# GpSimd row-gather schedule: smaller first burst, faster later rate, and spacing work between unpaced gathers

A Trainium2 kernel in raw Bass, reviewed for correctness before it was run.

## The reference

~~~python
import numpy as np
import jax
import jax.numpy as jnp
def _softmax(x, axis=-1):
    return jax.nn.softmax(x, axis=axis)
def _gelu(x):
    return jax.nn.gelu(x, approximate=True)
def _silu(x):
    return jax.nn.silu(x)
def _sigmoid(x):
    return jax.nn.sigmoid(x)
def _layernorm(x, axis=-1, eps=1e-05):
    m = jnp.mean(x, axis=axis, keepdims=True)
    v = jnp.var(x, axis=axis, keepdims=True)
    return (x - m) / jnp.sqrt(v + eps)
def _scatter_add(tgt, idx, src, axis=0):
    return tgt.at[idx].add(src)
def _segment_sum(src, seg, n):
    return jax.ops.segment_sum(src, seg, n)
kernel_name = 'mk_gnn_preln_d1_gnn_r64_054b67'
def setup_inputs(seed: int=0):
    np.random.seed(seed)
    _w = jnp.asarray
    def _rec_inputs():
        import jax
        import jax.numpy as jnp
        _gk = jax.random.key(seed)
        x = -0.0005207 + 1.001 * jax.random.normal(jax.random.fold_in(_gk, 1), (100000, 128), jnp.float32)
        src = jax.random.randint(jax.random.fold_in(_gk, 2), (25000,), 0, 100000, jnp.int32)
        dst = jnp.minimum((100000 * jax.random.uniform(jax.random.fold_in(_gk, 3), (25000,)) ** 2.0).astype(jnp.int32), 99999)
        _o = jnp.argsort(dst, stable=True)
        src = src[_o]
        dst = dst[_o]
        edge_type_50 = jax.random.randint(jax.random.fold_in(_gk, 12), (25000,), 0, 50, jnp.int32)
        return (x, src, dst, edge_type_50)
    x, src, dst, edge_type_50 = _rec_inputs()
    def _L0_gnn_setup():
        import jax, jax.numpy as jnp
        import numpy as np
        N_ENT = 256
        N_REL = 50
        D = 128
        B = 4
        E = 4096
        key = jax.random.key(seed)
        k1, k2, k3, k4, k5, k6 = jax.random.split(key, 6)
        x = jax.random.normal(k1, (N_ENT, D), dtype=jnp.float32)
        bases = jax.random.normal(k2, (B, D, D), dtype=jnp.float32) * 0.05
        comps = jax.random.normal(k3, (N_REL, B), dtype=jnp.float32)
        alpha = jax.random.normal(k4, (N_REL, 1), dtype=jnp.float32)
        edge_index = jax.random.randint(k5, (2, E), 0, N_ENT, dtype=jnp.int64)
        edge_type = jax.random.randint(k6, (E,), 0, N_REL, dtype=jnp.int64)
        return {'x': x, 'bases': bases, 'comps': comps, 'alpha': alpha, 'edge_index': edge_index, 'edge_type': edge_type}
    _L0_gnn_all = _L0_gnn_setup()
    _L0_gnn_in = {k: v for k, v in _L0_gnn_all.items() if k in ('bases', 'comps', 'alpha')}
    del _L0_gnn_all
    return {'x': x, 'src': src, 'dst': dst, 'edge_type_50': edge_type_50, 'L0_gnn_bases': _L0_gnn_in['bases'], 'L0_gnn_comps': _L0_gnn_in['comps'], 'L0_gnn_alpha': _L0_gnn_in['alpha']}
def reference(x, src, dst, edge_type_50, L0_gnn_bases, L0_gnn_comps, L0_gnn_alpha):
    import jax
    import jax.numpy as jnp
    def _L0_gnn_ref(x, bases, comps, alpha, edge_index, edge_type):
        import jax, jax.numpy as jnp
        import numpy as np
        N_ENT = 256
        N_REL = 50
        D = 128
        B = 4
        E = 4096
        n = x.shape[0]
        row, col = (edge_index[0], edge_index[1])
        ones = jnp.ones(row.shape, x.dtype)
        deg = jax.ops.segment_sum(ones, row, num_segments=n)
        deg_inv = jnp.where(deg > 0, jax.lax.rsqrt(jnp.maximum(deg, 1.0)), 0.0)
        norm = deg_inv[row] * deg_inv[col]
        h_j = x[col]
        c_e = comps[edge_type]
        hj_b = c_e[:, :, None] * h_j[:, None, :]
        msg = jnp.einsum('ebd,bdf->ef', hj_b, bases)
        msg = msg * alpha[edge_type] * norm[:, None]
        out = jax.ops.segment_sum(msg, row, num_segments=n)
        return out
    edge_index = jnp.stack([src, dst])
    h = jnp.maximum(_layernorm(x, axis=-1), 0.0)
    x = x + _L0_gnn_ref(h, L0_gnn_bases, L0_gnn_comps, L0_gnn_alpha, edge_index, edge_type_50)
    return x
_drawn_inputs = setup_inputs
def setup_inputs(seed=0):
    import zlib
    import numpy as np
    out = dict(_drawn_inputs(seed))
    spreads = {}
    factors = {}
    for name, (base, spread) in spreads.items():
        noise = np.random.default_rng([zlib.crc32(name.encode()), seed]).standard_normal(out[name].shape)
        drawn = base * np.exp(spread * noise) if base else spread * noise
        out[name] = jnp.asarray(drawn.astype(out[name].dtype))
    for name, factor in factors.items():
        out[name] = (out[name] * factor).astype(out[name].dtype)
    return out
~~~

## The kernel before

This version passed the check below.

~~~python
from contextlib import ExitStack
import concourse.bass as bass
from concourse import mybir
ALU = mybir.AluOpType
ACT = mybir.ActivationFunctionType
F32 = mybir.dt.float32
F16 = mybir.dt.float16
BF16 = mybir.dt.bfloat16
I32 = mybir.dt.int32
I16 = mybir.dt.int16
P = 128
GROUP = 4
EPS = 1e-5
def padded_rows(nodes):
    return -(-(nodes + GROUP * P + 1) // P) * P
def build(nc, x, src, dst, edge_type, bases, comps, alpha, out):
    N, D = x.shape
    E = src.shape[0]
    R, B = comps.shape
    TILES = -(-E // P)
    GROUPS = TILES // GROUP
    HALF = TILES // 2
    W = GROUP * P
    assert D == P and TILES == GROUPS * GROUP and TILES == 2 * HALF and HALF <= P
    LAST_ROWS = E // P - HALF
    LAST_EDGES = E % P
    SPARE = N
    PAD_NODE = N + GROUP * P
    LO = 198
    CHUNKS = 4
    assert CHUNKS * P * LO > PAD_NODE
    ONE = 1024
    assert E + ONE < 0x7C00
    BANK = 512
    SPLITS = 3
    LEAD = 8
    FIRST_LOOK = 3
    NORM_GROUPS = 7
    NORM_AT = (0, 3, *range(NORM_GROUPS, GROUPS + 1, NORM_GROUPS))
    NORMS = len(NORM_AT) - 1
    BATCH = 7
    BATCHES = TILES // BATCH
    assert NORM_AT[-1] == GROUPS and NORM_AT[1] <= FIRST_LOOK and BATCHES * BATCH == TILES
    NT = NORM_GROUPS * GROUP
    TYPE_TILES = 14
    TYPE_PARTS = TILES // TYPE_TILES
    TW = TYPE_TILES * P
    EDGE_RING = 4
    HOT_RING = 6
    TYPE_RING = 4
    SAME_RING = 3 * BATCH
    PART_RING = 7
    ACC_RING = 6
    def look_until(step):
        return min(GROUPS, step + LEAD + 1, FIRST_LOOK + 2 * (step + 1))
    def looks_at(step, j):
        a, b = (GROUP * look_until(s) for s in (step - 1, step))
        return list(range(a + (b - a) * j // GROUP, a + (b - a) * (j + 1) // GROUP))
    SUM_STEP, SUM_RATE = 3, 5
    HIST_GATHERS, FIRST_GATHERS = 56, 128
    def gathers_until(t):
        return min(TILES, FIRST_GATHERS + t // 2)
    def sums_until(step):
        return min(TILES, GROUP * max(0, step), max(0, step - SUM_STEP + 1) * SUM_RATE)
    def same_until(step):
        return min(TILES, max(0, (step - SUM_STEP + 2) * SUM_RATE + BATCH), sums_until(step + 1) + BATCH)
    STATS_BEFORE = 14
    def types_before(g):
        return min(TYPE_PARTS, max(0, g + 1))
    def stats_until(step):
        return min(STATS_BEFORE + 2 * (step + 1), gathers_until(sums_until(step - 1)) // GROUP)
    def sums_at(step, j):
        a, b = sums_until(step - 1), sums_until(step)
        return list(range(a + (b - a) * j // GROUP, a + (b - a) * (j + 1) // GROUP))
    COPIES = 50
    COPY_ROWS = N // COPIES
    COPY_RING = 2
    assert COPIES * COPY_ROWS == N and COPIES % COPY_RING == 0
    rows16_dram = nc.dram_tensor("edge_rows", (3, TILES * P), F16, kind="Internal").ap()
    src32_dram = nc.dram_tensor("src_rows", (TILES * P,), I32, kind="Internal").ap()
    with ExitStack() as ctx:
        def sb(name, shape, dt=F32):
            return ctx.enter_context(nc.sbuf_tensor(name, shape, dt))
        def sem(name):
            return ctx.enter_context(nc.semaphore(name))
        rows = sb("rows", [P, TILES * D])
        hot_words = (CHUNKS * P + LO) // 2
        early = CHUNKS * P + 16 * P + 2 * P + HOT_RING * hot_words + TYPE_RING * TW // 2 + TW
        EARLY_TILE = TILES - -(-early // D)
        at = [EARLY_TILE * D]
        def part(size, dt=F32):
            a = rows[:, at[0]:at[0] + size]
            at[0] += size
            return a if dt == F32 else a.bitcast(dt)
        iota_i = part(CHUNKS * P, I32)
        table_i = part(6 * P, I32)[0:HALF, :].rearrange("t (k p) -> t k p", p=P)
        table_f = part(4 * P)[0:HALF, :].rearrange("t (k p) -> t k p", p=P)
        table_hi = part(4 * P, I32)[0:HALF, :].rearrange("t (k p) -> t k p", p=P)
        table_row = part(3 * P, F16)[0:HALF, :].rearrange("t (k p) -> t k p", p=P)
        hots = part(HOT_RING * hot_words, F16).rearrange("p (b n) -> p b n", b=HOT_RING)
        type_row = part(TYPE_RING * TW // 2, F16).rearrange("p (b e) -> p b e", b=TYPE_RING)
        type_hot = part(TW, BF16).rearrange("p (b e) -> p b e", b=2)
        assert at[0] <= TILES * D
        def row(t):
            return rows[:, t * D:(t + 1) * D]
        dst_i = sb("dst_i", [P, TILES], I32)
        src_f = sb("src_f", [P, TILES])
        dst_f = sb("dst_f", [P, TILES])
        split_i = sb("split_i", [P, 2, TILES], I32)
        src_hi = sb("src_hi", [P, TILES])
        dst_hi = sb("dst_hi", [P, TILES])
        lo = sb("lo", [P, 2, TILES])
        iota_h = sb("iota_h", [P, CHUNKS * P], F16)
        ident = sb("ident", [P, P])
        later = sb("later", [P, 2 * P])
        chunk_i = sb("chunk_i", [P, CHUNKS], I32)
        chunk_id = sb("chunk_id", [P, CHUNKS])
        spare_i = sb("spare_i", [P, GROUP], I32)
        spare = sb("spare", [P, TILES])
        src_less_spare = sb("src_less_spare", [P, TILES])
        comps_sb = sb("comps_sb", [R, B])
        alpha_sb = sb("alpha_sb", [R, 1])
        comps_rest = sb("comps_rest", [R, B])
        comps_split = sb("comps_split", [R, SPLITS * B], BF16)
        coef_parts = sb("coef_parts", [P, TILES, SPLITS * B])
        coef_sum = sb("coef_sum", [P, NT, B])
        coef = sb("coef", [P, TILES, B])
        bases_sb = sb("bases_sb", [D, B, D])
        table_bits = sb("table_bits", [P, CHUNKS * LO], I16)
        table = table_bits[:].bitcast(F16)
        edge_row = sb("edge_row", [P, EDGE_RING, 2, W], F16)
        turned_hot = sb("turned_hot", [P, 2, CHUNKS, 2 * W], F16)
        masked = sb("masked", [P, 4, LO])
        picked = sb("picked", [P, 2, TILES])
        picked_bits = sb("picked_bits", [P, 2, NT], F16)
        degree = sb("degree", [P, 2, NT])
        has_degree = sb("has_degree", [P, NT])
        variance = sb("variance", [P, NT])
        norm_in = sb("norm_in", [P, 2, NT])
        norm_root = sb("norm_root", [P, NT])
        norm = sb("norm", [P, 2, NT])
        scratch = sb("scratch", [P, 2, GROUP, D])
        row_sum = sb("row_sum", [P, TILES])
        less_mean = sb("less_mean", [P, TILES])
        squares = sb("squares", [P, TILES])
        h = sb("h", [P, 2, GROUP, D])
        h_turned = sb("h_turned", [P, 2, GROUP, P])
        part_sum = sb("part_sum", [P, PART_RING, D])
        src_row = sb("src_row", [P, 2, (BATCH + 1) * P], I32)
        same = sb("same", [P, SAME_RING, 2 * P])
        copies = sb("copies", [P, TILES])
        kept = sb("kept", [P, 2, BATCH])
        is_last = sb("is_last", [P, 2, BATCH])
        carried = sb("carried", [P, 2, BATCH])
        sum_scale = sb("sum_scale", [P, TILES])
        scatter_idx = sb("scatter_idx", [P, TILES], I32)
        acc = sb("acc", [P, ACC_RING, D])
        pst = ctx.enter_context(nc.psum_tensor("pst", [P, 8, BANK], F32))
        LOOK, TURNED, SUMS, PRODUCT = 0, 2, 3, 4
        HIST = PRODUCT
        padded = sem("padded")
        tables_loaded = sem("tables_loaded")
        weights_loaded = sem("weights_loaded")
        spare_filled = sem("spare_filled")
        copied = [sem(f"copied{b}") for b in range(COPY_RING)]
        iota_ready = sem("iota_ready")
        ident_cleared = sem("ident_cleared")
        ident_ready = sem("ident_ready")
        dve_step = sem("dve_step")
        table_float = sem("table_float")
        table_turned = sem("table_turned")
        row_table_ready = sem("row_table_ready")
        rows_stored = sem("rows_stored")
        idx_ready = sem("idx_ready")
        type_row_loaded = [sem(f"type_row_loaded{b}") for b in range(TYPE_RING)]
        edge_row_loaded = [sem(f"edge_row_loaded{r}") for r in range(EDGE_RING)]
        src_row_loaded = [sem(f"src_row_loaded{b}") for b in range(2)]
        hot_ready = sem("hot_ready")
        hot_used = sem("hot_used")
        split_ready = sem("split_ready")
        type_hot_ready = sem("type_hot_ready")
        coef_ps = sem("coef_ps")
        coef_kept = sem("coef_kept")
        table_ready = sem("table_ready")
        turned_hot_ready = sem("turned_hot_ready")
        look_ps = sem("look_ps")
        picked_ready = sem("picked_ready")
        row_gathered = [sem(f"row_gathered{g}") for g in range(GROUPS)]
        row_summed = sem("row_summed")
        mean_ready = sem("mean_ready")
        row_squared = sem("row_squared")
        root_in = sem("root_in")
        root_done = sem("root_done")
        norm_ready = sem("norm_ready")
        h_ready = sem("h_ready")
        h_turned_ps = sem("h_turned_ps")
        h_turned_ready = sem("h_turned_ready")
        product_ready = sem("product_ready")
        first_part = sem("first_part")
        second_part = sem("second_part")
        third_part = sem("third_part")
        message_ready = sem("message_ready")
        same_ready = sem("same_ready")
        scatter_ready = sem("scatter_ready")
        sums_ps = sem("sums_ps")
        acc_ready = sem("acc_ready")
        scattered = [sem(f"scattered{b}") for b in range(2)]
        def load_types(engine, i):
            if i >= TYPE_RING:
                engine.wait_ge(type_hot_ready, i - TYPE_RING + 1)
            engine.dma_start(type_row[0:R, i % TYPE_RING, :],
                             rows16_dram[2, i * TW:(i + 1) * TW].rearrange("(o e) -> o e", o=1)
                             .to_broadcast([R, TW])).then_inc(type_row_loaded[i % TYPE_RING], 16)
        def load_edge_row(engine, g):
            if g >= EDGE_RING:
                engine.wait_ge(turned_hot_ready, g - EDGE_RING + 1)
            engine.dma_start(edge_row[:, g % EDGE_RING, :, :],
                             rows16_dram[0:2, g * W:(g + 1) * W].rearrange("(o k) e -> o k e", o=1)
                             .to_broadcast([P, 2, W])).then_inc(edge_row_loaded[g % EDGE_RING], 16)
        def load_src_row(engine, i):
            if i >= 2:
                engine.wait_ge(same_ready, BATCH * (i - 1))
            n = min(BATCH + 1, TILES - i * BATCH) * P
            engine.dma_start(src_row[:, i % 2, 0:n],
                             src32_dram[i * BATCH * P:i * BATCH * P + n].rearrange("(o e) -> o e", o=1)
                             .to_broadcast([P, n])).then_inc(src_row_loaded[i % 2], 16)
        block = ctx.enter_context(nc.Block())
        @block.sync
        def _(sp):
            def load_table(slot, array):
                sp.dma_start(table_i[:, slot, :], array[0:HALF * P].rearrange("(t p) -> t p", p=P)) \
                    .then_inc(tables_loaded, 16)
                full = (HALF + LAST_ROWS) * P
                sp.dma_start(table_i[0:LAST_ROWS, slot + 1, :],
                             array[HALF * P:full].rearrange("(t p) -> t p", p=P)).then_inc(tables_loaded, 16)
                sp.dma_start(table_i[LAST_ROWS:LAST_ROWS + 1, slot + 1, 0:LAST_EDGES],
                             array[full:E].rearrange("(t p) -> t p", t=1)).then_inc(tables_loaded, 16)
            sp.wait_ge(padded, 3)
            load_table(0, dst)
            load_table(2, src)
            load_table(4, edge_type)
            sp.dma_start(comps_sb[:], comps).then_inc(weights_loaded, 16)
            sp.dma_start(alpha_sb[:], alpha).then_inc(weights_loaded, 16)
            sp.dma_start(bases_sb[:], bases.rearrange("b d f -> d b f")).then_inc(weights_loaded, 16)
            extra = out.shape[0] - N
            sp.dma_start(out[N:N + extra, :], x[0:extra, :]).then_inc(spare_filled, 16)
            def copy(i):
                if i >= COPY_RING:
                    sp.wait_ge(copied[i % COPY_RING], 16 * (i // COPY_RING))
                a = i * COPY_ROWS
                flat_out, flat_x = (y[a:a + COPY_ROWS, :].rearrange("r d -> (r d)") for y in (out, x))
                sp.dma_start(flat_out.rearrange("(q e) -> q e", q=32), flat_x.rearrange("(q e) -> q e", q=32)) \
                    .then_inc(copied[i % COPY_RING], 16)
            copy(0)
            sp.wait_ge(row_table_ready, 2)
            for k in range(3):
                sp.dma_start(rows16_dram[k, :].rearrange("(h t p) -> t h p", h=2, p=P),
                             table_row[:, 2 * k:2 * k + 2, :]).then_inc(rows_stored, 16)
            sp.dma_start(src32_dram.rearrange("(h t p) -> t h p", h=2, p=P), table_i[:, 2:4, :]) \
                .then_inc(rows_stored, 16)
            sp.wait_ge(rows_stored, 16 * 4)
            for i in range(TYPE_RING):
                load_types(sp, i)
            for g in range(EDGE_RING):
                load_edge_row(sp, g)
            for i in range(2):
                load_src_row(sp, i)
            for i in range(1, COPIES):
                copy(i)
            sp.wait_ge(spare_filled, 16)
            for b in range(COPY_RING):
                sp.wait_ge(copied[b], 16 * (COPIES // COPY_RING))
            for b in range(2):
                sp.wait_ge(scattered[b], 16 * HALF)
        @block.gpsimd
        def _(pool):
            pool.iota(iota_i[:], [[1, CHUNKS * P]], base=0, channel_multiplier=0).then_inc(iota_ready, 1)
            pool.iota(chunk_i[:], [[P, CHUNKS]], base=0, channel_multiplier=1).then_inc(iota_ready, 1)
            pool.iota(spare_i[:], [[P, GROUP]], base=SPARE, channel_multiplier=1).then_inc(iota_ready, 1)
            pool.memset(ident[:], 0.0).then_inc(ident_cleared, 1)
            pool.memset(later[:, 0:P], 1.0).then_inc(ident_cleared, 1)
            pool.memset(later[:, P:2 * P], 1.0 / ONE).then_inc(ident_ready, 1)
            pool.wait_ge(ident_cleared, 2)
            pool.affine_select(out=ident[:], in_=ident[:], compare_op=ALU.not_equal, fill=1.0, base=0,
                               pattern=[[-1, P]], channel_multiplier=1).then_inc(ident_ready, 1)
            pool.affine_select(out=later[:, 0:P], in_=later[:, 0:P], compare_op=ALU.is_ge, fill=0.0, base=0,
                               pattern=[[1, P]], channel_multiplier=-1).then_inc(ident_ready, 1)
            def pace(t):
                if 0 < t < HIST_GATHERS:
                    pool.wait_ge(hot_used, t * TILES // HIST_GATHERS)
            def gather(t):
                g = t // GROUP
                pace(t)
                if t == EARLY_TILE:
                    pool.wait_ge(hot_used, TILES)
                    pool.wait_ge(coef_ps, TYPE_PARTS)
                    pool.wait_ge(rows_stored, 16 * 4)
                pool.indirect_dma_start(row(t), None, x,
                                        bass.IndirectOffsetOnAxis(ap=dst_i[:, t:t + 1], axis=0)) \
                    .then_inc(row_gathered[g], 16)
            pool.wait_ge(idx_ready, 1)
            for t in range(FIRST_GATHERS):
                gather(t)
            gathered = FIRST_GATHERS
            pool.wait_ge(spare_filled, 16)
            for b in range(COPY_RING):
                pool.wait_ge(copied[b], 16 * (COPIES // COPY_RING))
            for t in range(TILES):
                for u in range(gathered, gathers_until(t)):
                    gather(u)
                gathered = gathers_until(t)
                if t % BATCH == 0:
                    pool.wait_ge(scatter_ready, t // BATCH + 1)
                if t >= 2:
                    pool.wait_ge(scattered[t % 2], 16 * (t // 2))
                pool.wait_ge(acc_ready, t + 1)
                pool.indirect_dma_start(out, bass.IndirectOffsetOnAxis(ap=scatter_idx[:, t:t + 1], axis=0),
                                        acc[:, t % ACC_RING, :], None, compute_op=ALU.add) \
                    .then_inc(scattered[t % 2], 16)
        @block.vector
        def _(dve):
            steps = [0]
            def step(ins):
                steps[0] += 1
                ins.then_inc(dve_step, 1)
                dve.wait_ge(dve_step, steps[0])
            dve.memset(table_i[:, 1, :], 0).then_inc(padded, 1)
            dve.memset(table_i[:, 3, :], PAD_NODE).then_inc(padded, 1)
            dve.memset(table_i[:, 5, :], 0).then_inc(padded, 1)
            dve.wait_ge(iota_ready, 3)
            dve.tensor_copy(iota_h[:], iota_i[:])
            dve.tensor_copy(chunk_id[:], chunk_i[:])
            step(dve.tensor_copy(spare[:].rearrange("p (q j) -> p q j", j=GROUP),
                                 spare_i[:].rearrange("p (q j) -> p q j", q=1).to_broadcast([P, GROUPS, GROUP])))
            hi_scale, hi_bias = 1.0 / LO, 0.5 / LO - 0.5
            dve.wait_ge(tables_loaded, 16 * 9)
            step(dve.tensor_copy(table_f[:], table_i[:, 0:4, :]))
            dve.nop().then_inc(table_float, 1)
            step(dve.tensor_scalar(table_hi[:], table_f[:], hi_scale, hi_bias, ALU.mult, ALU.add))
            dve.tensor_copy(table_row[:, 0:4, :], table_hi[:]).then_inc(row_table_ready, 1)
            dve.tensor_copy(table_row[:, 4:6, :], table_i[:, 4:6, :]).then_inc(row_table_ready, 1)
            dve.wait_ge(table_turned, 1)
            turned = pst[:, LOOK, 0:4 * HALF].rearrange("p (k t) -> p k t", k=4)
            dve.tensor_copy(dst_i[:].rearrange("p (k t) -> p k t", k=2), turned[:, 0:2, :]).then_inc(idx_ready, 1)
            dve.tensor_copy(dst_f[:].rearrange("p (k t) -> p k t", k=2), turned[:, 0:2, :])
            step(dve.tensor_copy(src_f[:].rearrange("p (k t) -> p k t", k=2), turned[:, 2:4, :]))
            dve.tensor_scalar(split_i[:, 0, :], dst_f[:], hi_scale, hi_bias, ALU.mult, ALU.add)
            step(dve.tensor_scalar(split_i[:, 1, :], src_f[:], hi_scale, hi_bias, ALU.mult, ALU.add))
            dve.tensor_copy(dst_hi[:], split_i[:, 0, :])
            step(dve.tensor_copy(src_hi[:], split_i[:, 1, :]))
            dve.scalar_tensor_tensor(out=lo[:, 0, :], in0=dst_hi[:], scalar=-float(LO), in1=dst_f[:],
                                     op0=ALU.mult, op1=ALU.add)
            dve.tensor_tensor(src_less_spare[:], src_f[:], spare[:], ALU.subtract)
            step(dve.scalar_tensor_tensor(out=lo[:, 1, :], in0=src_hi[:], scalar=-float(LO), in1=src_f[:],
                                          op0=ALU.mult, op1=ALU.add))
            dve.wait_ge(weights_loaded, 16 * 3)
            step(dve.tensor_scalar(comps_rest[:], comps_sb[:], alpha_sb[:, 0:1], None, ALU.mult))
            for k in range(SPLITS):
                part_k = comps_split[:, k * B:(k + 1) * B]
                step(dve.tensor_copy(part_k, comps_rest[:]))
                if k < SPLITS - 1:
                    step(dve.tensor_tensor(comps_rest[:], comps_rest[:], part_k, ALU.subtract))
            dve.nop().then_inc(split_ready, 1)
            def type_hots(i):
                dve.wait_ge(type_row_loaded[i % TYPE_RING], 16 * (i // TYPE_RING + 1))
                if i >= 2:
                    dve.wait_ge(coef_ps, i - 1)
                dve.tensor_scalar(type_hot[0:R, i % 2, :], type_row[0:R, i % TYPE_RING, :], chunk_id[0:R, 0:1], None,
                                  ALU.is_equal).then_inc(type_hot_ready, 1)
            for t in range(TILES):
                if t >= HOT_RING:
                    dve.wait_ge(hot_used, t - HOT_RING + 1)
                b = t % HOT_RING
                dve.tensor_scalar(hots[:, b, 0:CHUNKS * P], iota_h[:], src_hi[:, t:t + 1], None, ALU.is_equal)
                dve.tensor_scalar(hots[:, b, CHUNKS * P:], iota_h[:, 0:LO], lo[:, 1, t:t + 1], None,
                                  ALU.is_equal).then_inc(hot_ready, 1)
                if t % TYPE_TILES == TYPE_TILES - 1:
                    type_hots(t // TYPE_TILES)
            dve.wait_ge(hot_used, TILES)
            for c in range(CHUNKS):
                dve.tensor_scalar(table_bits[:, c * LO:(c + 1) * LO], pst[:, HIST + c, 0:LO], float(ONE), None,
                                  ALU.add).then_inc(table_ready, 1)
            def turned_hots(g):
                dve.wait_ge(edge_row_loaded[g % EDGE_RING], 16 * (g // EDGE_RING + 1))
                if g >= 2:
                    dve.wait_ge(look_ps, GROUP * (g - 1))
                hi = edge_row[:, g % EDGE_RING, :, :].rearrange("p k e -> p (k e)")
                for c in range(CHUNKS):
                    last = dve.tensor_scalar(turned_hot[:, g % 2, c, :], hi, chunk_id[:, c:c + 1], None, ALU.is_equal)
                last.then_inc(turned_hot_ready, 1)
            def pick(t):
                dve.wait_ge(look_ps, t + 1)
                for k in range(2):
                    last = dve.scalar_tensor_tensor(out=masked[:, 2 * (t % 2) + k, :], in0=iota_h[:, 0:LO],
                                                    scalar=lo[:, k, t:t + 1],
                                                    in1=pst[:, LOOK + t % 2, k * LO:(k + 1) * LO],
                                                    op0=ALU.is_equal, op1=ALU.mult, accum_out=picked[:, k, t:t + 1])
                last.then_inc(picked_ready, 1)
            def norms_in(n):
                t = slice(NORM_AT[n] * GROUP, NORM_AT[n + 1] * GROUP)
                u = slice(0, t.stop - t.start)
                bits = picked_bits[:].bitcast(I16)
                dve.wait_ge(picked_ready, t.stop)
                dve.wait_ge(row_squared, NORM_AT[n + 1])
                dve.tensor_scalar(variance[:, u], squares[:, t], 1.0 / D, EPS, ALU.mult, ALU.add)
                step(dve.tensor_copy(picked_bits[:, :, u], picked[:, :, t]))
                dve.tensor_scalar(has_degree[:, u], bits[:, 0, u], float(ONE), 1.0, ALU.subtract, ALU.min)
                step(dve.tensor_scalar(degree[:, :, u], bits[:, :, u], float(ONE), 1.0, ALU.subtract, ALU.max))
                step(dve.tensor_tensor(norm_in[:, 0, u], degree[:, 0, u], degree[:, 1, u], ALU.mult))
                dve.tensor_tensor(norm_in[:, 1, u], norm_in[:, 0, u], variance[:, u], ALU.mult).then_inc(root_in, 1)
            def norms_out(n):
                t = slice(NORM_AT[n] * GROUP, NORM_AT[n + 1] * GROUP)
                u = slice(0, t.stop - t.start)
                parts = coef_parts[:, t, :]
                if n == 0:
                    dve.wait_ge(coef_kept, TYPE_PARTS)
                step(dve.tensor_tensor(coef_sum[:, u, :], parts[:, :, 0:B], parts[:, :, B:2 * B], ALU.add))
                step(dve.tensor_tensor(coef_sum[:, u, :], coef_sum[:, u, :], parts[:, :, 2 * B:3 * B], ALU.add))
                dve.wait_ge(root_done, n + 1)
                step(dve.reciprocal(norm[:, 0, u], norm_root[:, u]))
                step(dve.tensor_tensor(norm[:, 1, u], norm[:, 0, u], has_degree[:, u], ALU.mult))
                dve.tensor_tensor(coef[:, t, :], coef_sum[:, u, :],
                                  norm[:, 1, u].rearrange("p (t o) -> p t o", o=1).to_broadcast([P, u.stop, B]),
                                  ALU.mult).then_inc(norm_ready, 1)
            def combine(pair):
                def add(t, term, before, after, to):
                    dve.wait_ge(before, t + 1)
                    dve.scalar_tensor_tensor(out=to, in0=pst[:, PRODUCT + t % 4, term * D:(term + 1) * D],
                                             scalar=coef[:, t, term:term + 1], in1=part_sum[:, t % PART_RING, :],
                                             op0=ALU.mult, op1=ALU.add).then_inc(after, 1)
                for t in pair:
                    add(t, 1, first_part, second_part, part_sum[:, t % PART_RING, :])
                for t in pair:
                    add(t, 2, second_part, third_part, part_sum[:, t % PART_RING, :])
                for t in pair:
                    add(t, 3, third_part, message_ready, row(t))
            def same_src(t):
                i, j = t // BATCH, t % BATCH
                b = i % 2
                if j == 0:
                    dve.wait_ge(src_row_loaded[b], 16 * (i // 2 + 1))
                if t >= SAME_RING:
                    dve.wait_ge(sums_ps, t - SAME_RING + 2)
                w = 2 * P if t + 1 < TILES else P
                dve.scalar_tensor_tensor(out=same[:, t % SAME_RING, 0:w], in0=src_row[:, b, j * P:j * P + w],
                                         scalar=src_f[:, t:t + 1], in1=later[:, 0:w], op0=ALU.is_equal,
                                         op1=ALU.mult, accum_out=copies[:, t:t + 1]).then_inc(same_ready, 1)
                if j == BATCH - 1:
                    scatter_small(i)
            def scatter_small(i):
                b = i % 2
                t = slice(i * BATCH, (i + 1) * BATCH)
                dve.wait_ge(same_ready, (i + 1) * BATCH)
                dve.scalar_tensor_tensor(out=kept[:, b, :], in0=copies[:, t], scalar=1.0, in1=src_less_spare[:, t],
                                         op0=ALU.is_equal, op1=ALU.mult)
                dve.tensor_scalar(is_last[:, b, :], copies[:, t], 1.5, None, ALU.is_lt)
                step(dve.tensor_scalar(carried[:, b, :], copies[:, t], 1.0, float(ONE - 1), ALU.is_gt, ALU.mult))
                dve.tensor_tensor(scatter_idx[:, t], kept[:, b, :], spare[:, t], ALU.add)
                dve.scalar_tensor_tensor(out=sum_scale[:, t], in0=carried[:, b, :], scalar=1.0, in1=is_last[:, b, :],
                                         op0=ALU.add, op1=ALU.mult).then_inc(scatter_ready, 1)
            hots_done, norms_started, norms_ended = 0, 0, 0
            for g in range(FIRST_LOOK):
                while hots_done < min(g + 2, GROUPS):
                    turned_hots(hots_done)
                    hots_done += 1
                for j in range(GROUP):
                    pick(g * GROUP + j)
            norms_in(norms_started)
            norms_started += 1
            norms_out(norms_ended)
            norms_ended += 1
            for k in range(GROUPS):
                for pair in range(0, GROUP, 2):
                    combine(range(k * GROUP + pair, k * GROUP + pair + 2))
                    for j in (pair, pair + 1):
                        for t in looks_at(k, j):
                            pick(t)
                            looked = t + 1
                    if pair == 0:
                        while hots_done < min(GROUPS, looked // GROUP + 2, look_until(k) + 1):
                            turned_hots(hots_done)
                            hots_done += 1
                        if norms_ended < norms_started:
                            norms_out(norms_ended)
                            norms_ended += 1
                    a, b = same_until(k - 1), same_until(k)
                    for t in range(a + (b - a) * pair // GROUP, a + (b - a) * (pair + 2) // GROUP):
                        same_src(t)
                if norms_started < NORMS and look_until(k) >= NORM_AT[norms_started + 1]:
                    norms_in(norms_started)
                    norms_started += 1
            for t in range(same_until(GROUPS - 1), TILES):
                same_src(t)
        @block.scalar
        def _(act):
            def stats(g):
                act.wait_ge(row_gathered[g], 16 * GROUP)
                for j in range(GROUP):
                    t = g * GROUP + j
                    last = act.activation(scratch[:, 0, j, :], row(t), ACT.Copy, accum_out=row_sum[:, t:t + 1])
                last.then_inc(row_summed, 1)
                act.wait_ge(row_summed, g + 1)
                t = slice(g * GROUP, (g + 1) * GROUP)
                act.activation(less_mean[:, t], row_sum[:, t], ACT.Copy, scale=-1.0 / D).then_inc(mean_ready, 1)
                act.wait_ge(mean_ready, g + 1)
                for j in range(GROUP):
                    t = g * GROUP + j
                    last = act.activation(scratch[:, 1, j, :], row(t), ACT.Square, bias=less_mean[:, t:t + 1],
                                          accum_out=squares[:, t:t + 1])
                last.then_inc(row_squared, 1)
            def keep_coef(i):
                act.wait_ge(coef_ps, i + 1)
                n = SPLITS * B
                act.activation(coef_parts[:, i * TYPE_TILES:(i + 1) * TYPE_TILES, :].rearrange("p t b -> p (t b)"),
                               pst[:, TURNED + i % 2, 0:TYPE_TILES * n], ACT.Copy).then_inc(coef_kept, 1)
            def root(n):
                act.wait_ge(root_in, n + 1)
                u = slice(0, (NORM_AT[n + 1] - NORM_AT[n]) * GROUP)
                act.activation(norm_root[:, u], norm_in[:, 1, u], ACT.Sqrt).then_inc(root_done, 1)
            def relu(g):
                if g >= 2:
                    act.wait_ge(h_turned_ps, g - 1)
                else:
                    act.wait_ge(row_squared, g + 1)
                for j in range(GROUP):
                    t = g * GROUP + j
                    last = act.activation(h[:, g % 2, j, :], row(t), ACT.Relu, bias=less_mean[:, t:t + 1])
                last.then_inc(h_ready, 1)
            def keep_turned(g):
                act.wait_ge(h_turned_ps, g + 1)
                if g >= 2:
                    act.wait_ge(product_ready, GROUP * (g - 1))
                act.activation(h_turned[:, g % 2, :, :].rearrange("p t e -> p (t e)"), pst[:, TURNED, :], ACT.Copy) \
                    .then_inc(h_turned_ready, 1)
            def first(t):
                if t % GROUP == 0 and t // GROUP in NORM_AT:
                    act.wait_ge(norm_ready, NORM_AT.index(t // GROUP) + 1)
                act.wait_ge(product_ready, t + 1)
                if t >= PART_RING:
                    act.wait_ge(message_ready, t - PART_RING + 1)
                act.activation(part_sum[:, t % PART_RING, :], pst[:, PRODUCT + t % 4, 0:D], ACT.Copy,
                               scale=coef[:, t, 0:1]).then_inc(first_part, 1)
            def keep_sum(t):
                if t % BATCH == 0:
                    act.wait_ge(scatter_ready, t // BATCH + 1)
                act.wait_ge(sums_ps, t + 1)
                if t >= ACC_RING:
                    u = t - ACC_RING
                    act.wait_ge(scattered[u % 2], 16 * (u // 2 + 1))
                act.activation(acc[:, t % ACC_RING, :], pst[:, SUMS, 0:D], ACT.Copy, scale=sum_scale[:, t:t + 1]) \
                    .then_inc(acc_ready, 1)
            for g in range(STATS_BEFORE):
                for i in range(types_before(g - 1), types_before(g)):
                    keep_coef(i)
                    if i + TYPE_RING < TYPE_PARTS:
                        load_types(act, i + TYPE_RING)
                stats(g)
            batch, edge, rooted = 2, EDGE_RING, 1
            root(0)
            relu(0)
            relu(1)
            keep_turned(0)
            done_stats = STATS_BEFORE
            for k in range(GROUPS):
                while edge < min(GROUPS, look_until(k) + 1):
                    load_edge_row(act, edge)
                    edge += 1
                while batch < BATCHES and (batch - 1) * BATCH <= same_until(k - 1):
                    load_src_row(act, batch)
                    batch += 1
                for j in range(GROUP):
                    first(k * GROUP + j)
                    for t in sums_at(k, j):
                        keep_sum(t)
                    if j == 0 and k + 1 < GROUPS:
                        keep_turned(k + 1)
                        if rooted < NORMS and look_until(k - 1) >= NORM_AT[rooted + 1]:
                            root(rooted)
                            rooted += 1
                    if j == 1 and k + 2 < GROUPS:
                        relu(k + 2)
                for g in range(done_stats, stats_until(k)):
                    stats(g)
                done_stats = stats_until(k)
            for t in range(sums_until(GROUPS - 1), TILES):
                keep_sum(t)
        @block.tensor
        def _(pe):
            pe.wait_ge(ident_ready, 3)
            pe.wait_ge(table_float, 1)
            for k in range(4):
                last = pe.transpose(pst[:, LOOK, k * HALF:(k + 1) * HALF], table_f[:, k, :], ident[0:HALF, 0:HALF])
            last.then_inc(table_turned, 1)
            def turn_types(i):
                if i == 0:
                    pe.wait_ge(split_ready, 1)
                pe.wait_ge(type_hot_ready, i + 1)
                if i >= 2:
                    pe.wait_ge(coef_kept, i - 1)
                n = SPLITS * B
                for j in range(TYPE_TILES):
                    last = pe.matmul(pst[:, TURNED + i % 2, j * n:(j + 1) * n], type_hot[0:R, i % 2, j * P:(j + 1) * P],
                                     comps_split[:], start=True, stop=True)
                last.then_inc(coef_ps, 1)
            for t in range(TILES):
                b = t % HOT_RING
                pe.wait_ge(hot_ready, t + 1)
                for c in range(CHUNKS):
                    last = pe.matmul(pst[:, HIST + c, 0:LO], hots[:, b, c * P:(c + 1) * P], hots[:, b, CHUNKS * P:],
                                     start=(t == 0), stop=(t == TILES - 1))
                last.then_inc(hot_used, 1)
                if t % TYPE_TILES == TYPE_TILES - 1:
                    turn_types(t // TYPE_TILES)
            def look(t):
                g, j = t // GROUP, t % GROUP
                if j == 0:
                    pe.wait_ge(turned_hot_ready, g + 1)
                if t >= 2:
                    pe.wait_ge(picked_ready, t - 1)
                for k in range(2):
                    for c in range(CHUNKS):
                        last = pe.matmul(pst[:, LOOK + t % 2, k * LO:(k + 1) * LO],
                                         turned_hot[:, g % 2, c, k * W + j * P:k * W + (j + 1) * P],
                                         table[:, c * LO:(c + 1) * LO], start=(c == 0), stop=(c == CHUNKS - 1))
                last.then_inc(look_ps, 1)
            def turn(g):
                pe.wait_ge(h_ready, g + 1)
                if g >= 1:
                    pe.wait_ge(h_turned_ready, g)
                for j in range(GROUP):
                    last = pe.transpose(pst[:, TURNED, j * P:(j + 1) * P], h[:, g % 2, j, :], ident[:])
                last.then_inc(h_turned_ps, 1)
            def multiply(t):
                g, j = t // GROUP, t % GROUP
                if j == 0:
                    pe.wait_ge(h_turned_ready, g + 1)
                if t >= 4:
                    pe.wait_ge(message_ready, t - 3)
                pe.matmul(pst[:, PRODUCT + t % 4, :], h_turned[:, g % 2, j, :], bases_sb[:].rearrange("d b f -> d (b f)"),
                          start=True, stop=True).then_inc(product_ready, 1)
            def add_same(t):
                pe.wait_ge(same_ready, t + 1)
                pe.wait_ge(message_ready, t + 1)
                if t >= 1:
                    pe.wait_ge(acc_ready, t)
                last = pe.matmul(pst[:, SUMS, 0:D], same[:, t % SAME_RING, 0:P], row(t), start=True, stop=(t == 0))
                if t >= 1:
                    last = pe.matmul(pst[:, SUMS, 0:D], same[:, (t - 1) % SAME_RING, P:2 * P],
                                     acc[:, (t - 1) % ACC_RING, :], start=False, stop=True)
                last.then_inc(sums_ps, 1)
            pe.wait_ge(table_ready, CHUNKS)
            for t in range(FIRST_LOOK * GROUP):
                look(t)
            pe.wait_ge(coef_kept, TYPE_PARTS)
            pe.wait_ge(weights_loaded, 16 * 3)
            turn(0)
            for k in range(GROUPS):
                if k + 1 < GROUPS:
                    turn(k + 1)
                for j in range(GROUP):
                    multiply(k * GROUP + j)
                    todo = sums_at(k, j)
                    for t in todo[:1]:
                        add_same(t)
                    for t in looks_at(k, j):
                        look(t)
                    for t in todo[1:]:
                        add_same(t)
            for t in range(sums_until(GROUPS - 1), TILES):
                add_same(t)
_INS = ['x', 'src', 'dst', 'edge_type_50', 'L0_gnn_bases', 'L0_gnn_comps', 'L0_gnn_alpha']
def kernel(**inputs):
    import numpy as _np
    import concourse.bacc as _bacc
    from concourse import mybir as _mybir
    from concourse.bass_utils import run_bass_kernel_spmd as _run
    nc = _bacc.Bacc("TRN2", target_bir_lowering=False, num_devices=1)
    arrays, args = {}, []
    for name in _INS:
        a = _np.ascontiguousarray(inputs[name])
        arrays[f"in_{name}_dram"] = a
        args.append(nc.dram_tensor(f"in_{name}_dram", a.shape, _mybir.dt.from_np(a.dtype), kind="ExternalInput").ap())
    nodes, width = inputs["x"].shape
    args.append(nc.dram_tensor("out_dram", (padded_rows(nodes), width), _mybir.dt.float32,
                               kind="ExternalOutput").ap())
    build(nc, *args)
    r = _run(nc, [arrays], core_ids=[0])
    return r.results[0]["out_dram"][:nodes]
~~~

## The change

The change rebalances the GpSimd queue, which issues both the indirect row gathers and the accumulating scatters. The opening burst drops from 128 to 116 gathers. The remaining gathers are spread among the scatters at three per five instead of one per two, so scatters can start sooner while every row still arrives in time. Gathers 56 to 115, which the histogram no longer paces, are each preceded by a short memset of a scratch tile, so that they do not crowd the DMA queues.

~~~diff
--- before.py
+++ after.py
@@ -56,11 +56,11 @@
     def looks_at(step, j):
         a, b = (GROUP * look_until(s) for s in (step - 1, step))
         return list(range(a + (b - a) * j // GROUP, a + (b - a) * (j + 1) // GROUP))
     SUM_STEP, SUM_RATE = 3, 5
-    HIST_GATHERS, FIRST_GATHERS = 56, 128
+    HIST_GATHERS, FIRST_GATHERS = 56, 116
     def gathers_until(t):
-        return min(TILES, FIRST_GATHERS + t // 2)
+        return min(TILES, FIRST_GATHERS + 3 * t // 5)
     def sums_until(step):
         return min(TILES, GROUP * max(0, step), max(0, step - SUM_STEP + 1) * SUM_RATE)
     def same_until(step):
         return min(TILES, max(0, (step - SUM_STEP + 2) * SUM_RATE + BATCH), sums_until(step + 1) + BATCH)
@@ -154,8 +154,9 @@
         carried = sb("carried", [P, 2, BATCH])
         sum_scale = sb("sum_scale", [P, TILES])
         scatter_idx = sb("scatter_idx", [P, TILES], I32)
         acc = sb("acc", [P, ACC_RING, D])
+        beat = sb("beat", [P, 2 * D])
         pst = ctx.enter_context(nc.psum_tensor("pst", [P, 8, BANK], F32))
         LOOK, TURNED, SUMS, PRODUCT = 0, 2, 3, 4
         HIST = PRODUCT
         padded = sem("padded")
@@ -287,8 +288,10 @@
                                pattern=[[1, P]], channel_multiplier=-1).then_inc(ident_ready, 1)
             def pace(t):
                 if 0 < t < HIST_GATHERS:
                     pool.wait_ge(hot_used, t * TILES // HIST_GATHERS)
+                elif HIST_GATHERS <= t < FIRST_GATHERS:
+                    pool.memset(beat[:], 0.0)
             def gather(t):
                 g = t // GROUP
                 pace(t)
                 if t == EARLY_TILE:
~~~

## The check

The check is the build for the chip, then a run in the instruction-level simulator with its race detector on. The run must end, and the outputs must be finite and agree with the reference within bounds. The ways it can end:

A. it passes
B. a data race: two accesses to the same memory (SBUF, PSUM or DRAM) that nothing orders, a PSUM bank conflict among them
C. a semaphore race: a wait that different increments can meet, or an increment or clear that is not ordered with a wait and can change what the wait sees
D. deadlock or hang: instructions wait on each other for ever, whether the build finds the cycle, the simulator stops, or the run times out
E. NaN or inf turns up in an output or on the way
F. wrong values: finite, but they differ from the reference by more than the check allows
G. a read of memory that was never written or still holds another tile's data, or an access out of bounds
H. the build refuses the kernel: no space, an operand or instruction that the hardware rules do not allow, or a check of the builder such as low-precision accumulation
I. the chip stops the program with an error

## The review, before the run

**SBUF space (least trust).** Every `sb(...)` tensor goes into one `ExitStack` and none is freed, so the sizes add up. Bytes per partition before the change:

- `rows` 196·128·4 = 100352; `same` 21504; `turned_hot` 16384; `coef_parts` 9408.
- `edge_row` and `src_row` 8192 each; `scratch`, `h` and `h_turned` 4096 each.
- `part_sum` 3584; `masked` 3168; `coef` 3136; `acc` 3072; `bases_sb` 2048. Running total 191328.
- Thirteen [P, 196] 4-byte tensors at 784 = 10192; `split_i`, `lo` and `picked` 1568 each; `table_bits` 1584. Running total 207808.
- `iota_h`, `ident` and `later` 2560; `chunk_i`, `chunk_id` and `spare_i` 48; the comps and alpha tiles 60; `coef_sum` 448; the seven norm tiles 1120; `kept`, `is_last` and `carried` 168.

The total is 212212 bytes. The Trainium skill's "SBUF — State Buffer" page gives 224 KiB active per partition, less 16 KiB of DMA-descriptor scratch. That leaves about 208 KiB, or 212992 bytes. The earlier version therefore fitted with 780 bytes free, and with about 350 free if each tensor is rounded up to 32 bytes.

`beat = sb("beat", [P, 2 * D])` needs 2·128·4 = 1024 bytes. The sum becomes 213236, which is 244 over. `beat` is not carved from `rows` through `part(...)`, so it reuses no space. The limit must be above 192 KiB, because the old version passed. Only a limit clearly above 208 KiB would admit the new tile.

**`beat` ordering.** `pool.memset(beat[:], 0.0)` runs for t = 56 to 115, which is 60 writes to the same bytes. No memset increments a semaphore, and Pool waits on none between them. Nothing reads `beat`, so values cannot suffer. A race detector that counts unsynchronised same-engine write-after-write would still object. The existing code spaces junk outputs carefully: `scratch` has one slot per j, and `masked` has four slots. This is the second suspicion if the build succeeds.

**Overlay of early buffers.** `early` = 10322 words, so `EARLY_TILE` = 196 − 81 = 115. The first burst now ends at tile 115. That gather still waits on `hot_used` 196, `coef_ps` 14 and `rows_stored` 64 before overwriting the overlay. Later gathers follow it on the same queue. Safe.

**Gather coverage.** `116 + 3 * t // 5` reaches 196 at t = 134, inside the 196-trip loop. `gathered` is monotone, so each tile is gathered once and every `row_gathered[g]` reaches 64. Safe.

**ACT stats against Pool.** `stats_until(k)` uses the same `gathers_until`. Gathers below `gathers_until(sums_until(k - 1))` need only scatters below `sums_until(k - 1)`. Their `keep_sum` calls come earlier on ACT, and their `scatter_ready` was already awaited there. No cycle.

**Deadlines.** Sample values of `stats_until` are 16 at k=0, 32 at k=8, 35 at k=11, 42 at k=23, 48 at k=33 and 49 at k=35.

- `relu(k + 2)` at step k needs k+3 groups of stats, which are always present.
- `norms_in` for 35, 42 and 49 groups runs at the ends of steps 26, 33 and 40. The needed stats are issued at steps 11, 23 and 35.
- ACT reaches `root(7)` at k=41, after all 49 stats. No hang.

**`pace`.** Its histogram branch for 0 < t < 56 is unchanged. Calls with t ≥ 116 match neither branch.

**PSUM, operands and numerics.** No bank, matmul, index, dtype or formula changes. The memset writes SBUF only, which GpSimd may do. `scattered[t % 2]` and `acc_ready` counts are untouched.

The arithmetic on space is the first suspicion, and no line closes it.

Chances: A 6%, B 8%, C 1%, D 2%, E 0.5%, F 1%, G 1%, H 80%, I 0.5%.

Forecast: H.

## The result

The version was refused by the build.

~~~text
AssertionError: ran out of SBUF while allocating tensor beat (dt.float32[128, 256]); need 1024B, have 192B (base=229152, top=229344)
  line 689, in kernel: build(nc, *args)
  line 158, in build: beat = sb("beat", [P, 2 * D])
  line 83, in sb: return ctx.enter_context(nc.sbuf_tensor(name, shape, dt))
~~~

## The repair

A later version passed the same check. Against the failing version:

~~~diff
--- before.py
+++ after.py
@@ -155,7 +155,7 @@
         sum_scale = sb("sum_scale", [P, TILES])
         scatter_idx = sb("scatter_idx", [P, TILES], I32)
         acc = sb("acc", [P, ACC_RING, D])
-        beat = sb("beat", [P, 2 * D])
+        beat = sb("beat", [P, 40])
         pst = ctx.enter_context(nc.psum_tensor("pst", [P, 8, BANK], F32))
         LOOK, TURNED, SUMS, PRODUCT = 0, 2, 3, 4
         HIST = PRODUCT
@@ -173,6 +173,7 @@
         row_table_ready = sem("row_table_ready")
         rows_stored = sem("rows_stored")
         idx_ready = sem("idx_ready")
+        beat_ended = sem("beat_ended")
         type_row_loaded = [sem(f"type_row_loaded{b}") for b in range(TYPE_RING)]
         edge_row_loaded = [sem(f"edge_row_loaded{r}") for r in range(EDGE_RING)]
         src_row_loaded = [sem(f"src_row_loaded{b}") for b in range(2)]
@@ -286,11 +287,15 @@
                                pattern=[[-1, P]], channel_multiplier=1).then_inc(ident_ready, 1)
             pool.affine_select(out=later[:, 0:P], in_=later[:, 0:P], compare_op=ALU.is_ge, fill=0.0, base=0,
                                pattern=[[1, P]], channel_multiplier=-1).then_inc(ident_ready, 1)
+            beats = [0]
             def pace(t):
                 if 0 < t < HIST_GATHERS:
                     pool.wait_ge(hot_used, t * TILES // HIST_GATHERS)
                 elif HIST_GATHERS <= t < FIRST_GATHERS:
-                    pool.memset(beat[:], 0.0)
+                    for _ in range(2):
+                        beats[0] += 1
+                        pool.memset(beat[:], 0.0).then_inc(beat_ended, 1)
+                        pool.wait_ge(beat_ended, beats[0])
             def gather(t):
                 g = t // GROUP
                 pace(t)
~~~

## Which parts matter

Each of these was run through the same check:

- only the part of the repair at lines 158 to 158 (from `beat = sb("beat", [P, 2 * D])`) of the failing version: failed with a data race ("RaceCondition: Single-core race (core 0) / WRITE(beat) without proper synchronization with prior op WRITE(beat) which is Pool instruction #70, but this WRITE is only synchronized with Pool instructions through #13. / Prior Instruction I-422 :  PL Memset out=[dt.float32@beat_set:[[40, 128], [1, 40]]] mode=Const constant=0 ")
- only the part of the repair at lines 176 to 176 (from `type_row_loaded = [sem(f"type_row_loaded{b}") for b in range(TYPE_RING`) of the failing version: was refused by the build, as before
- only the part of the repair at lines 289 to 289 (from `def pace(t):`) of the failing version: was refused by the build, as before
- the repair without its part at lines 158 to 158 (from `beat = sb("beat", [P, 2 * D])`) of the failing version: was refused by the build, as before
- the repair without its part at lines 293 to 293 (from `pool.memset(beat[:], 0.0)`) of the failing version: failed with a data race ("RaceCondition: Single-core race (core 0) / WRITE(beat) without proper synchronization with prior op WRITE(beat) which is Pool instruction #70, but this WRITE is only synchronized with Pool instructions through #13. / Prior Instruction I-422 :  PL Memset out=[dt.float32@beat_set:[[40, 128], [1, 40]]] mode=Const constant=0 ")

## Why

The refusal comes from one added line, `beat = sb("beat", [P, 2 * D])`. With D = 128 it asks for 256 fp32 values, or 1024 bytes, on every partition. The message says "need 1024B, have 192B (base=229152, top=229344)". The allocator had 229344 − 229152 = 192 bytes left, so the tensor was 832 bytes too large.

The space was gone because every `sb(...)` call enters the same `ExitStack`, and nothing leaves it before the kernel ends. The tensors declared before `beat` add up to 212212 bytes, or 212640 with each rounded up to 32 bytes. The largest is `rows`, at 100352. The tensor also does not use `part(...)`, which is how the early buffers share bytes with `rows`. `beat` is the last SBUF tensor declared, so the traceback stops there.

The reported `top` is 32 bytes below 224 KiB (229376). If the 16 KiB descriptor scratch sits below `base`, then 229152 − 16384 = 212768 bytes were in use, 128 more than the rounded count. The evidence does not show where allocation starts or what the 128 and 32 bytes are.

The repair cures the refusal with `beat = sb("beat", [P, 40])`. That is 160 bytes, which fits in 192 with 32 to spare. Run alone, this line gets past the build; the repair without it is refused as before. It truly removes the shortage.

A second fault stood behind the first. With only the smaller tile, the run fails with "WRITE(beat) without proper synchronization with prior op WRITE(beat)". In the failing version `pool.memset(beat[:], 0.0)` is issued for t = 56 to 115. It has no `then_inc`, and the gathers between these memsets add no wait. The one gather in that range with waits is t = 115 (`EARLY_TILE`), and there `pace(t)` runs before them. So no semaphore wait orders one write of `beat` with the next.

The repair orders them: each memset carries `.then_inc(beat_ended, 1)` and is followed by `pool.wait_ge(beat_ended, beats[0])`. The count rises by one per memset and Pool waits for it at once. Without this part the same race returns. The new semaphore and `beats = [0]` only serve it; the two runs that held just one of those parts were refused as before.

`for _ in range(2)` issues two short memsets in place of one long one. That is a matter of delay, since one memset with its wait would be ordered as well (not run).

The new gather counts, `FIRST_GATHERS` = 116 and `3 * t // 5`, are untouched by the repair, and the repaired version passes with them. They cause neither failure, though `FIRST_GATHERS` bounds the range in which the memsets are issued.

## On a chip

The build stops, so no program from this version reaches a chip. Had the tensor been placed at the printed base, it would have ended at 230176, past 224 KiB; the Trainium skill's SBUF page calls the space above the active size on trn2 an unbacked hole, but no run shows what such a write would do. By the code, the unordered memsets behind it all write the same zero to bytes that nothing reads, so no wrong output follows from them.

## The review in hindsight

The review was right. What decided it was adding up every `sb(...)` tensor, noting that "none is freed", and comparing the sum with about 208 KiB. It also saw that `beat` does not come out of `rows`.

Its margin was too generous. It gave 780 bytes free, or about 350 with rounding, and put the new sum "244 over". The tool shows 192 bytes free and a shortfall of 832. The "244 over" figure used the unrounded sum although the review had just mentioned rounding, and the tool's free space is a further 160 bytes below the rounded estimate (352 against 192), which the code does not explain. The verdict did not depend on this, because 1024 exceeds every one of these figures. A tensor of around 300 bytes would have been forecast to fit, and would not have.

The second suspicion, unordered writes to `beat`, was correct too. The run with only the smaller tile failed in exactly that way. Letter H was still the right choice, since the build stops first.

## What to carry to other kernels

When a change adds an on-chip tensor to a kernel that keeps everything allocated to the end, sum the bytes per partition, round each tensor up, and treat a few hundred bytes of computed slack as unproven. A throwaway tile costs as much as a real one, so size it to what is left.

Repeated writes to a scratch tile that nobody reads can still need ordering for the race detector, even from one engine, as here on GpSimd. After finding the first failure, read on: here a smaller tile alone only uncovered the race.
